# A change to a kernel

A Trainium2 kernel in raw Bass. Each change is traced through the code before it is run; then its result is given, and at the end why.

## The inputs

From the reference program:

~~~python
kernel_name = 'mk_xattn_ffn_d4_seqx_r8_367e93'
~~~

The reference program's inputs, by name, type and shape:

~~~text
x: float32 [4, 512, 128]
ctx_1024: float32 [4, 77, 128]
mask_BxS2_bf1: bool [4, 77]
mask_Bx1xSxS2_fk1: float32 [4, 1, 512, 77]
mask_BxS2_bk0: bool [4, 77]
L0_xattn_Wq: float32 [128, 128]
L0_xattn_bq: float32 [128]
L0_xattn_Wk: float32 [128, 128]
L0_xattn_bk: float32 [128]
L0_xattn_Wv: float32 [128, 128]
L0_xattn_bv: float32 [128]
L0_xattn_Wo: float32 [128, 128]
L0_xattn_bo: float32 [128]
L0_ffn_Wg: float32 [128, 8]
L0_ffn_gamma: float32 [8, 128]
L0_ffn_beta: float32 [8, 128]
L0_ffn_W1: float32 [8, 128, 512]
L0_ffn_b1: float32 [8, 512]
L0_ffn_W2: float32 [8, 512, 128]
L0_ffn_b2: float32 [8, 128]
L1_xattn_ln_x_g: float32 [128]
L1_xattn_ln_x_b: float32 [128]
L1_xattn_ln_l_g: float32 [128]
L1_xattn_ln_l_b: float32 [128]
L1_xattn_qn_g: float32 [64]
L1_xattn_kn_g: float32 [64]
L1_xattn_Wq: float32 [128, 1024]
L1_xattn_Wkv: float32 [128, 2048]
L1_xattn_Wout: float32 [1024, 128]
L1_xattn_bout: float32 [128]
L1_ffn_router_w: float32 [8, 128]
L1_ffn_actor_w1: float32 [50, 128]
L1_ffn_actor_b1: float32 [50]
L1_ffn_actor_w2: float32 [6, 50]
L1_ffn_actor_b2: float32 [6]
L1_ffn_gate_w: float32 [8, 336, 128]
L1_ffn_up_w: float32 [8, 336, 128]
L1_ffn_down_w: float32 [8, 128, 336]
L2_xattn_wq: float32 [128, 128]
L2_xattn_bq: float32 [128]
L2_xattn_wk: float32 [128, 128]
L2_xattn_bk: float32 [128]
L2_xattn_wv: float32 [128, 128]
L2_xattn_bv: float32 [128]
L2_xattn_wo: float32 [128, 128]
L2_xattn_bo: float32 [128]
L2_ffn_P_w: float32 [64, 128]
L2_ffn_U1: float32 [12, 64]
L2_ffn_U2: float32 [12, 64]
L2_ffn_U3: float32 [12, 64]
L2_ffn_W1: float32 [12, 512, 128]
L2_ffn_W2: float32 [12, 128, 512]
L2_ffn_b2: float32 [12, 128]
L3_xattn_ln_gamma: float32 [128]
L3_xattn_ln_beta: float32 [128]
L3_xattn_Wq: float32 [128, 512]
L3_xattn_Wkv: float32 [128, 1024]
L3_xattn_Wout: float32 [512, 128]
L3_ffn_router_w: float32 [128, 8]
L3_ffn_router_b: float32 [8]
L3_ffn_sw1: float32 [128, 256]
L3_ffn_sb1: float32 [256]
L3_ffn_sw2: float32 [256, 128]
L3_ffn_sb2: float32 [128]
L3_ffn_rw1: float32 [8, 128, 256]
L3_ffn_rb1: float32 [8, 256]
L3_ffn_rw2: float32 [8, 256, 128]
L3_ffn_rb2: float32 [8, 128]
~~~

## The kernel

This version passes the check below. Parts that the changes do not touch are left out, as marked.

~~~python
import math
from collections import namedtuple
from contextlib import ExitStack
import concourse.bass as bass
from concourse import mybir
F32 = mybir.dt.float32
F32R = mybir.dt.float32r
U8 = mybir.dt.uint8
U32 = mybir.dt.uint32
ALU = mybir.AluOpType
ACT = mybir.ActivationFunctionType
AX = mybir.AxisListType
P = 128
BATCH, SEQ, KEYS = 4, 512, 77
TILES = BATCH * SEQ // P
TPB = SEQ // P
HALVES = 2
NORM_EPS = 1e-5
VECS = {}
for _name, _n in (("L0_bq", 1), ("L0_bk", 1), ("L2_bq", 1), ("L2_bk", 1), ("L1_xg", 1), ("L1_xb", 1), ("L1_lg", 1), ("L1_lb", 1), ("L1_qg", 1),
                  ("L1_kg", 1), ("L1f_b1", 1), ("L3_g", 1), ("L3_b", 1)):
    VECS[_name] = (sum(n for _, n in VECS.values()), _n)
NVEC = sum(n for _, n in VECS.values())
ROWS = ["L0_bv", "L0_bo", "L1_bout", "L2_bv", "L2_bo", "L3f_rb", "L1f_b2"]
class Core:
    def __init__(self, nc, ctx, dram, layers):
        self.nc, self.ctx, self.dram, self.layers = nc, ctx, dram, layers
        self.ps = ctx.enter_context(nc.psum_tensor("banks", [P, 8, 512], F32))
        self.spread = {tag: nc.dram_tensor(f"spread_{tag}", (P, P), F32).ap() for tag in ("L0f", "L1f", "L3f")}
        self.resid = self.sb(ctx, "resid", [P, TILES, P])
        self.normT = self.sb(ctx, "normT", [P, TILES * P])
        self.norm_high, self.norm_low = (self.sb(ctx, f"norm_{n}", [P, TILES * P], F32R) for n in ("high", "low"))
        self.norm_stage = self.sb(ctx, "norm_stage", [P, HALVES, TPB, P])
        self.norm_small = [{n: self.sb(ctx, f"norm_{n}{i}", [P, *shape]) for n, shape in (
            ("stats", [TILES, 6]), ("mean", [TILES]), ("work", [3, TILES]), ("square", [2, TILES]), ("root", [2, TILES]), ("inverse", [2, TILES]), ("std2", [TILES]))}
            for i in range(2)]
        self.fetched = [self.sb(ctx, f"fetched{i}", [P, 2300]) for i in range(2)]
        self.ident = self.sb(ctx, "ident", [P, P])
        self.vecs = self.sb(ctx, "vecs", [P, NVEC])
        self.rows = self.sb(ctx, "rows", [P, len(ROWS), P])
        self.ctxT = self.sb(ctx, "ctxT", [P, BATCH, KEYS])
        self.head16 = self.sb(ctx, "head16", [P, 16])
        self.pairsum = self.sb(ctx, "pairsum", [P, P])
        self.one = self.sb(ctx, "one", [P, 1])
        self.count12 = self.sb(ctx, "count12", [P, 12])
    def sb(self, ctx, name, shape, dt=F32):
        return ctx.enter_context(self.nc.sbuf_tensor(f"sb_{name}", shape, dt))
    def sem(self, name):
        return self.nc.alloc_semaphore(name)
    def retire(self, before):
        self.nc.clear_and_free_semaphores(self.nc.allocated_since(before))
        self.nc.all_engine_barrier()
    def pair(self, name):
        return [self.sem(f"{name}{u}") for u in range(HALVES)]
    def vec(self, name, i=0):
        at = VECS[name][0] + i
        return self.vecs[:, at:at + 1]
    def row(self, name):
        return self.rows[:, ROWS.index(name), :]
def split_product(pe, out, stationary, moving, start=True, stop=True):
    (sh, sl), (mh, ml) = stationary, moving
# ... lines 62 to 70 stand in the diff
    def __call__(self, ins, base=0):
        self.n += 1
        ins.then_inc(self.sem, 1)
        self.eng.wait_ge(self.sem, base + self.n)
def bcast(ap, dims):
    for i, d in enumerate(dims):
        if d is not None:
            ap = ap.unsqueeze(i + 1)
    shape = [ap.shape[0]] + [s if d is None else d for d, s in zip(dims, ap.shape[1:])]
    return ap.broadcast_to(shape)
def constants(c, norm, fetch):
    nc, d = c.nc, c.dram
    loaded, x_in, built, vecs_in, ident_ready = c.sem("loaded"), c.sem("x_in"), c.sem("built"), c.sem("vecs_in"), c.sem("ident_ready")
    counts = c.ctx.enter_context(nc.sbuf_tensor("counts", [P, 12], mybir.dt.int32))
    early = c.ctx.enter_context(ExitStack())
    made = LatentContext(c, early)
    with nc.Block() as block:
        @block.sync
        def _(sp):
            sp.dma_start(c.resid[:], d["x"]).then_inc(x_in, 16)
            sp.dma_start(c.ctxT[:], d["ctxT"]).then_inc(loaded, 16)
            fetch.sync(sp)
            sp.dma_start(c.rows[:], d["rows"]).then_inc(loaded, 16)
            sp.wait_ge(loaded, 32)
        @block.gpsimd
        def _(pool):
            step = InOrder(pool, built)
            pool.memset(c.ident[:], 0.0)
            pool.memset(c.head16[:], 1.0)
            pool.memset(c.one[:], 1.0)
            pool.memset(c.pairsum[:], 0.0)
            step(pool.iota(counts[:], pattern=[[1, 12]], base=0, channel_multiplier=0))
            pool.tensor_copy(c.count12[:], counts[:])
            pool.affine_select(out=c.ident[:], in_=c.ident[:], compare_op=ALU.not_equal, fill=1.0, base=0,
                               pattern=[[-1, P]], channel_multiplier=1)
            step(pool.affine_select(out=c.head16[:], in_=c.head16[:], compare_op=ALU.is_ge, fill=0.0, base=0,
                                    pattern=[[-8, 16]], channel_multiplier=1))
            step(pool.affine_select(out=c.head16[:], in_=c.head16[:], compare_op=ALU.is_ge, fill=0.0, base=7,
                                    pattern=[[8, 16]], channel_multiplier=-1))
            step(pool.memset(c.pairsum[0:64, 0:64], 1.0))
            step(pool.memset(c.pairsum[64:128, 64:128], 1.0))
            pool.engine_nop().then_inc(ident_ready, 1)
            made.gpsimd(pool)
        @block.tensor
        def _(pe):
            pe.wait_ge(ident_ready, 1)
            made.tensor(pe)
            norm.turn(pe, 0, 1)
            norm.turn(pe, 1, 2)
        @block.scalar
        def _(act):
            made.sync(act)
            act.dma_start(c.vecs[:], d["vecs"]).then_inc(vecs_in, 16)
            made.scalar(act, vecs_in)
            norm.roots(act, 0, 3)
            norm.take(act, 0, 1)
            norm.take(act, 1, 2)
        @block.vector
        def _(dve):
            dve.wait_ge(ident_ready, 1)
            made.vector(dve, vecs_in)
            dve.wait_ge(x_in, 16)
            norm.moments(dve, 0, 3)
            norm.scales(dve, 0, 3)
            norm.normalise(dve, 0)
            norm.normalise(dve, 1)
    return made, early
class Fetch:
    def __init__(self, c, tag, turn, tiles):
        self.tile, self.sem, self.loads, at = {}, {}, [], 0
        for name, shape, loads in tiles:
            size = math.prod(shape[1:])
            view = c.fetched[turn % 2][0:shape[0], at:at + size]
            if len(shape) > 2:
                names = "abc"[:len(shape) - 1]
                view = view.rearrange(f"p ({' '.join(names)}) -> p {' '.join(names)}", **dict(zip(names, shape[1:])))
            self.tile[name] = view
            for part, loaded, source in loads:
                if loaded not in self.sem:
                    self.sem[loaded] = c.sem(f"{tag}_fetched_{loaded}")
# ... lines 151 to 157 left out
class Norm:
    def __init__(self, c, tag, turn, early=3, inner_eps=None, gain=None, shift=None, split=False):
        self.early = early
        self.c, self.split, self.inner_eps, self.gain, self.shift = c, split, inner_eps, gain, shift
# ... lines 162 to 174 left out
        c, at = self.c, slice(first * TPB, last * TPB)
# ... lines 176 to 192 left out
        at = slice(first * TPB, last * TPB)
# ... lines 194 to 196 left out
        at = slice(first * TPB, last * TPB)
# ... lines 198 to 209 left out
    def turn(self, pe, b, bank):
        pe.wait_ge(self.staged, b + 1)
        for t in range(TPB):
            ins = pe.transpose(self.c.ps[:, bank, t * P:(t + 1) * P], self.stage[:, b % HALVES, t, :], self.c.ident[:])
        ins.then_inc(self.turned, 1)
    def take(self, act, b, bank):
        act.wait_ge(self.turned, b + 1)
        out = self.normT[:, b * SEQ:(b + 1) * SEQ]
        if self.gain is None:
            ins = act.activation(out, self.c.ps[:, bank, :], ACT.Copy)
        else:
            ins = act.activation(out, self.c.ps[:, bank, :], ACT.Identity, bias=self.shift, scale=self.gain)
        ins.then_inc(self.ready, 1)
    def part(self, dve, b):
        self.wait(dve, b)
        at = slice(b * SEQ, (b + 1) * SEQ)
        self.step(dve, dve.tensor_copy(self.high[:, at], self.normT[:, at]))
        dve.tensor_tensor(self.low[:, at], self.normT[:, at], self.high[:, at], ALU.subtract).then_inc(self.parted, 1)
    def wait(self, eng, b=BATCH - 1):
# ... lines 229 to 234 left out
def cross_attention(c, norm, fetch, nxt, tag, H, D, score_scale, mask):
    nc, ps = c.nc, c.ps
# ... lines 237 to 240 left out
    GROUPS = H // GROUP
    PROBS = TPB
    biased = split = FB == 1
    on_pe = split and mask == "scaled"
    def masked_on_pe(n):
        return on_pe and n < TILES and n % 2 == 1
    with ExitStack() as ctx:
# ... lines 248 to 250 left out
        kdiag = c.sb(ctx, f"{tag}_kdiag", [P, BATCH, FB, HB, KEYS], F32R if split else F32)
        if split:
            kdiag_low = c.sb(ctx, f"{tag}_kdiag_low", [P, BATCH, FB, HB, KEYS], F32R)
            kT_high, kT_low = (c.sb(ctx, f"{tag}_kT_{n}", [P, FB, BATCH * KEYS], F32R) for n in ("high", "low"))
            q_high, q_low = (c.sb(ctx, f"{tag}_q_{n}", [P, HALVES, SEQ], F32R) for n in ("high", "low"))
# ... lines 256 to 264 left out
        qT = c.sb(ctx, f"{tag}_qT", [P, HALVES, FB, SEQ])
# ... lines 266 to 281 left out
        PV, Y, Q = (6, 7, (6, 6)) if split else (5, 6, (7, 4))
        if split:
            K_AT, V_AT, TURN = (0,), Y, 4
# ... lines 285 to 291 left out
        AHEAD, SCORES_AT = 3, GROUPS - 2 if split else GROUPS
        def later(n, k):
            return 0 <= n + k < TILES
        with nc.Block() as block:
# ... lines 296 to 301 left out
            def _(pool):
# ... lines 303 to 328 left out
                if on_pe:
                    pool.tensor_copy(eye[:], c.ident[:]).then_inc(eye_ready, 1)
                if split:
                    low_keys(0)
                if split:
# ... lines 334 to 336 left out
                if split:
# ... lines 338 to 340 left out
                for n in range(TILES):
                    if split and n % TPB == 2 and n // TPB + 1 < BATCH:
# ... lines 343 to 346 left out
                    if split and n in (3, 6):
# ... lines 348 to 352 left out
            def _(pe):
# ... lines 354 to 362 left out
                def queries(b, j):
                    if j >= 2:
                        pe.wait_ge(q_ready, b * FB + j - 1)
                    pe.matmul(ps[:, Q[j % 2], :], wq[:, j * P:(j + 1) * P], c.normT[:, b * SEQ:(b + 1) * SEQ], start=True, stop=True).then_inc(q_done, 1)
                def wait_scores_read(n):
                    if mask is None or masked_on_pe(n):
                        pe.wait_ge(shifted, n + 1)
                    else:
                        pe.wait_ge(masked, masks_added(n) + 1)
                def scores(n):
                    b, i = n // TPB, n % TPB
                    if i == 0 and split:
                        pe.wait_ge(kdiag_low_ready, b + 1)
                        pe.wait_ge(q_low_ready, b + 1)
                    elif i == 0:
                        pe.wait_ge(q_ready, b * FB + FB)
                    if i == 0:
                        pe.wait_ge(kdiag_ready, (b + 1) * FB)
                    if n > 0:
                        wait_scores_read(n - 1)
                    t = i * P
                    keys = kdiag[:, b:b + 1]
                    if split:
                        high, low = (x[:, b:b + 1].rearrange("p b j (g h) k -> p (b j g) (h k)", g=BANKS) for x in (kdiag, kdiag_low))
                        for g in range(BANKS):
                            last = split_product(pe, ps[:, g, 0:H // BANKS * KEYS], (q_high[:, b % HALVES, t:t + P], q_low[:, b % HALVES, t:t + P]),
                                                 (high[:, g], low[:, g]), stop=not masked_on_pe(n))
                        if masked_on_pe(n):
                            if n == 1:
                                pe.wait_ge(eye_ready, 1)
                            pe.wait_ge(mask_parted, n // 2 + 1)
                            for x in (mask_high, mask_low):
                                for g in range(BANKS):
                                    last = pe.matmul(ps[:, g, 0:H // BANKS * KEYS], eye[:], x[:, n // 2, :], start=False, stop=x is mask_low)
                    else:
                        for j in range(FB):
                            last = pe.matmul(ps[:, j // 2, j % 2 * HB * KEYS:(j % 2 + 1) * HB * KEYS], qT[:, b % HALVES, j, t:t + P],
                                             keys[:, :, j].rearrange("p b h k -> p (b h k)"), start=True, stop=True)
                    last.then_inc(scored, 1)
                def turn(n, g):
                    pe.wait_ge(normed, n * 2 + g * 2 // GROUPS + 1)
                    if g >= 2:
                        pe.wait_ge(turn_read, n * GROUPS + g - 1)
                    for a in range(GROUP):
                        h = g * GROUP + a
                        last = pe.transpose(ps[0:KEYS, TURN + g % 2, a * P:(a + 1) * P], prob[:, n % PROBS, h * KEYS:(h + 1) * KEYS], c.ident[:])
                    last.then_inc(turned, 1)
                def product(n, g):
                    if n == 0 and g == 0 and biased:
                        pe.wait_ge(v_ready, GROUP)
                    pe.wait_ge(turn_read, n * GROUPS + g + 1)
                    for a in range(GROUP):
                        h = g * GROUP + a
                        if FB == 1:
                            last = pe.matmul(ps[a * COLS:(a + 1) * COLS, PV, 0:P], v_all[:, n // TPB, h, :], probT[:, h, :], start=(g == 0), stop=(g == GROUPS - 1))
                        else:
                            last = pe.matmul(ps[h % 2 * D:(h % 2 + 1) * D, PV, h // 2 * P:(h // 2 + 1) * P], v_all[:, n // TPB, h, :], probT[:, h, :], start=True, stop=True)
                    if g == GROUPS - 1:
                        last.then_inc(pv_done, 1)
                def output(n):
                    pe.wait_ge(mixed_ready, n + 1)
                    pe.wait_ge(y_added, n + 1)
                    for j in range(FB):
                        last = pe.matmul(ps[:, Y, 0:P], mixedT[:, j * P:(j + 1) * P], wo[:, j, :], start=(j == 0), stop=(j == FB - 1))
                    last.then_inc(y_done, 1)
                def tile(n):
                    project = list(range(FB)) if n % TPB == 0 and later(n, TPB) else []
                    def next_queries():
                        if project:
                            queries(n // TPB + 1, project.pop(0))
                    early = split and project and n > 0
                    if early:
                        output(n - 1)
                    next_queries()
                    turn(n, 0)
                    next_queries()
                    turn(n, 1)
                    next_queries()
                    if n > 0 and not early:
                        output(n - 1)
                    for g in range(GROUPS):
                        if g > 0 and g + 1 < GROUPS:
# ... lines 445 to 450 stand in the diff
                        scores(n + AHEAD)
                if not biased:
                    pe.wait_ge(v_ready, BATCH)
                norm.wait(pe, 0)
                for j in range(FB):
                    queries(0, j)
                if split:
                    keep_busy(pe, c, TURN, 10)
                for n in range(AHEAD):
                    scores(n)
                    if n == 0 and split:
                        keep_busy(pe, c, TURN, 10)
                    if n == 1:
                        norm.turn(pe, 2, TURN)
                        norm.turn(pe, 3, TURN + 1)
                        if split:
                            keep_busy(pe, c, PV, 12)
                norm.wait(pe)
                for n in range(TILES):
                    tile(n)
                wait_scores_read(TILES - 1)
                nxt.norm.turn(pe, 0, 0)
                output(TILES - 1)
                nxt.norm.turn(pe, 1, 1)
            @block.scalar
            def _(act):
                if biased:
                    act.wait_ge(k_done, 1)
                    act.activation(kT[:, 0, :], ps[:, K_AT[0], 0:BATCH * KEYS], ACT.Identity, bias=c.vec(f"{tag}_bk")).then_inc(kT_ready, 1)
                    act.wait_ge(kT_ready, 1)
                    act.activation(kT_high[:], kT[:], ACT.Copy).then_inc(k_high_ready, 1)
                    if on_pe:
                        fetch.wait(act, "mask")
                        act.activation(mask_raw[:], masks, ACT.Copy, scale=-1e9).then_inc(mask_scaled, 1)
                else:
                    for j in range(FB):
                        act.wait_ge(k_done, j + 1)
                        act.activation(kT[:, j, :], ps[:, K_AT[j], 0:BATCH * KEYS], ACT.Copy).then_inc(kT_ready, 1)
                    for b in range(BATCH):
                        act.wait_ge(v_done, b + 1)
                        act.activation(v_all[:, b].rearrange("k h v -> k (h v)"), ps[0:KEYS, V_AT[b], :], ACT.Copy).then_inc(v_ready, 1)
                norm.roots(act, norm.early, BATCH)
                def queries(b, j):
                    act.wait_ge(q_done, b * FB + j + 1)
                    if biased:
                        act.activation(qT[:, b % HALVES, j, :], ps[:, Q[j % 2], :], ACT.Identity, bias=bq[:], scale=score_scale).then_inc(q_ready, 1)
                    else:
                        act.activation(qT[:, b % HALVES, j, :], ps[:, Q[j % 2], :], ACT.Copy, scale=score_scale).then_inc(q_ready, 1)
                def high_queries(b):
                    act.wait_ge(q_ready, b + 1)
                    act.activation(q_high[:, b % HALVES], qT[:, b % HALVES, 0, :], ACT.Copy).then_inc(q_high_ready, 1)
                def exps(n):
                    act.wait_ge(shifted, n + 1)
                    act.activation(prob[:, n % PROBS, :], prob[:, n % PROBS, :], ACT.Exp).then_inc(exped, 1)
                def group_turned(n, g):
                    act.wait_ge(turned, n * GROUPS + g + 1)
                    act.activation(probT[:, g * GROUP:(g + 1) * GROUP, :].rearrange("k h t -> k (h t)"), ps[0:KEYS, TURN + g % 2, :], ACT.Copy).then_inc(turn_read, 1)
                def mixed(n):
                    act.wait_ge(pv_done, n + 1)
                    act.activation(mixedT[:], ps[:, PV, 0:FB * P], ACT.Copy).then_inc(mixed_ready, 1)
                def tile(n):
                    project = list(range(FB)) if n % TPB == 0 and later(n, TPB) else []
                    for g in range(GROUPS):
                        if project:
                            queries(n // TPB + 1, project.pop(0))
                        if g == SCORES_AT and later(n, 2):
                            exps(n + 2)
                        group_turned(n, g)
                    for j in project:
                        queries(n // TPB + 1, j)
                    mixed(n)
                    if SCORES_AT == GROUPS and later(n, 2):
                        exps(n + 2)
                    if split and n % TPB == 0 and later(n, TPB):
                        high_queries(n // TPB + 1)
                if biased:
                    act.wait_ge(prepared, 1)
                for j in range(FB):
                    queries(0, j)
                if split:
# ... lines 531 to 546 left out
            def _(dve):
                if biased:
                    dve.tensor_scalar(bq[:], c.vec(f"{tag}_bq"), score_scale, None, ALU.mult).then_inc(prepared, 1)
                def spread_keys(b):
                    member = c.head16[:].rearrange("p (a g) -> p g a", g=GROUP) if FB == 1 else c.pairsum[:, 0:P:D].unsqueeze(1)
                    for j in range(FB):
                        dve.wait_ge(k_high_ready if split else kT_ready, j + 1)
                        dve.tensor_tensor(kdiag[:, b, j].rearrange("p (g a) k -> p g a k", g=member.shape[1]),
                                          bcast((kT_high if split else kT)[:, j, b * KEYS:(b + 1) * KEYS], list(member.shape[1:]) + [None]),
                                          bcast(member, [None, None, KEYS]), ALU.mult).then_inc(kdiag_ready, 1)
                norm.moments(dve, norm.early, BATCH)
                if split:
# ... lines 559 to 599 left out
                def add(n):
# ... lines 601 to 604 left out
                    dve.tensor_tensor(x, ps[:, Y, 0:P], x, ALU.add).then_inc(y_added, 1)
# ... lines 606 to 726 left out
class Sampled:
# ... lines 728 to 744 left out
    def tensor(self, pe):
# ... lines 746 to 750 left out
        for b in range(BATCH):
            if b == BATCH - 1:
                pe.wait_ge(self.hid_ready, 1)
            pe.matmul(c.ps[0:self.HID, self.BANKS[b], :], self.a1[:], c.normT[:, b * SEQ:(b + 1) * SEQ], start=True, stop=True).then_inc(self.hid_done, 1)
# ... lines 755 to 760 left out
    def scalar(self, act):
        self.soft.scalar(act)
        for b in range(BATCH):
            act.wait_ge(self.hid_done, b + 1)
            act.activation(self.hid[:, b * SEQ:(b + 1) * SEQ], self.c.ps[0:self.HID, self.BANKS[b], :], ACT.Gelu_apprx_tanh,
# ... lines 766 to 819 left out
def dense_experts(c, norm, fetch, nxt, tag, router_kind, kind, R, F, lag):
    nc, ps = c.nc, c.ps
# ... lines 822 to 828 left out
    FIRST_PART = 2 * SEQ
    with ExitStack() as ctx:
# ... lines 831 to 839 left out
        gate = c.sb(ctx, f"{tag}_gate", [R, HBANKS, SEQ]) if gated else None
        raw = c.sb(ctx, f"{tag}_raw", [R, lag, F, SEQ])
        hid_high, hid_low = (c.sb(ctx, f"{tag}_hid_{n}", [R, SLOTS, F, SEQ], F32R) for n in ("high", "low"))
        weightT, wide = c.sb(ctx, f"{tag}_weightT", [P, P]), c.sb(ctx, f"{tag}_wide", [P, HALVES, TILES * P])
        share, total = c.sb(ctx, f"{tag}_share", [P, HALVES, SEQ]), c.sb(ctx, f"{tag}_summed", [P, BATCH, SEQ])
# ... lines 845 to 855 left out
        with nc.Block() as block:
            @block.sync
            def _(sp):
# ... lines 859 to 866 left out
                def spread(e):
                    if e == HALVES and FIRST == 0:
                        sp.wait_ge(weighed, BATCH)
                    elif e >= HALVES + FIRST:
# ... lines 871 to 888 left out
            def _(pool):
# ... lines 890 to 907 left out
                def add(s):
# ... lines 909 to 912 left out
                    elif s // BATCH > 1:
# ... lines 914 to 928 left out
            def _(pe):
# ... lines 930 to 940 left out
                def hidden(s, f):
# ... lines 942 to 946 left out
                    for m in range(MM):
                        at = slice((m * F + f) * R, (m * F + f + 1) * R)
                        split_product(pe, ps[0:R, n % HBANKS * MM + m, :], (w1_high[:, e % 2, at], w1_low[:, e % 2, at]),
                                      norm.parts(b * SEQ, (b + 1) * SEQ)).then_inc(hid_done, 1)
# ... lines 951 to 966 left out
                def turn_weights():
# ... lines 968 to 970 left out
                    pe.transpose(ps[:, SIDE, 0:P], route.weight[:].rearrange("p n e -> p (n e)"), c.ident[:]).then_inc(weight_turned, 1)
                def turn_back(b):
                    pe.wait_ge(hid_read, STEPS * F)
                    pe.wait_ge(combined, STEPS - 2 * BATCH + b + 1)
                    for t in range(TPB):
                        last = pe.transpose(ps[:, b, t * P:(t + 1) * P], total[:, b, t * P:(t + 1) * P], c.ident[:])
                    last.then_inc(back, 1)
                if folded:
                    keep_busy(pe, c, YBANKS[0], 8)
                    shift(0)
                keep_busy(pe, c, YBANKS[0], 8 if folded else 20 if gated else 10)
# ... lines 982 to 1064 left out
            def _(dve):
# ... lines 1066 to 1082 left out
                def lows(s):
                    for f in range(F):
# ... lines 1085 to 1089 left out
                        elif f % GROUP == GROUP - 1:
                            take_low(n)
                def wait_spread(e, b):
                    if b == 0 and e == FIRST:
                        dve.wait_ge(wide_begun, 16)
                    elif b == (FIRST_PART // SEQ if e == FIRST else 0):
                        dve.wait_ge(wide_in[e % 2], spreads(e) * 16)
                def weigh_first(b):
                    wait_spread(0, b)
                    dve.wait_ge(out_read, BATCH)
                    dve.tensor_tensor(total[:, b, :], total[:, b, :], wide[:, 0, b * SEQ:(b + 1) * SEQ], ALU.mult).then_inc(weighed, 1)
                def combine(s):
# ... lines 1102 to 1107 left out
                    elif e == 0:
                        dve.tensor_scalar(onto, y, bias, None, ALU.add).then_inc(out_read, 1)
                    else:
                        wait_spread(e, b)
                        spread = wide[:, e % 2, b * SEQ:(b + 1) * SEQ]
# ... lines 1113 to 1141 left out
                for s in range(STEPS):
# ... lines 1143 to 1149 left out
                    elif gated and then == STEPS:
# ... lines 1151 to 1170 left out
class LatentContext:
# ... lines 1172 to 1192 left out
    def tensor(self, pe):
        pe.wait_ge(self.staged, 1)
        for b in range(BATCH):
            last = pe.transpose(self.c.ps[:, 0, b * KEYS:(b + 1) * KEYS], self.stage[:, b, :], self.c.ident[0:KEYS, 0:KEYS])
# ... lines 1197 to 1203 left out
    def vector(self, dve, vecs_in):
# ... lines 1205 to 1223 left out
        dve.scalar_tensor_tensor(out=self.negblock[:], in0=self.c.ident[:, 0:TPB], scalar=-1.0, in1=self.c.ident[:, 64:64 + TPB],
# ... lines 1225 to 1236 left out
def latent_attention(c, norm, fetch, nxt, made):
    nc, ps = c.nc, c.ps
# ... lines 1239 to 1241 left out
    KL, Q, NKL, NQL, V4, SUM, Y, MT, KC, NKC, VC = range(11)
# ... lines 1243 to 1245 left out
    for turn in range(TURNS + 1):
        extra = {0: KC, 1: NKC, 2: VC}.get(turn % BATCH)
        SIDES += [(kind, of) for kind, of, there in (
            (SUM, turn - 1, turn > 0), (Q, turn + 2, turn + 2 < TURNS), (V4, turn + 1, turn + 1 < TURNS),
            (extra, turn // BATCH + 1, extra is not None and turn // BATCH + 1 < PAIRS and turn < TURNS),
            (KL, turn + 3, turn + 3 < TURNS), (NKL, turn + 2, turn + 2 < TURNS), (Y, turn - 1, turn > 0), (NQL, turn + 2, turn + 2 < TURNS),
            (MT, turn + 1, turn + 1 < TURNS)) if there]
    BY_DVE = (KL, NKL, Y, MT)
    with ExitStack() as ctx:
# ... lines 1255 to 1257 left out
        k_raw, q_raw = c.sb(ctx, "L1_k_raw", [P, 2, SEQ]), c.sb(ctx, "L1_q_raw", [P, SEQ])
        k_sq, q_sq = c.sb(ctx, "L1_k_sq", [P, SEQ]), c.sb(ctx, "L1_q_sq", [P, SEQ])
        k_sq_parts, q_sq_parts = ([c.sb(ctx, f"L1_{x}_sq_{n}", [P, SEQ], F32R) for n in ("high", "low")] for x in "kq")
        pairsum = c.sb(ctx, "L1_pairsum", [P, P], F32R)
        k_inv, q_inv = (c.sb(ctx, f"L1_{n}", [P, SEQ]) for n in ("k_inv", "q_inv"))
        k_high, k_low, q_high, q_low = (c.sb(ctx, f"L1_{n}", [P, BATCH, SEQ], F32R) for n in ("k_high", "k_low", "q_high", "q_low"))
# ... lines 1264 to 1267 left out
        lead = c.sb(ctx, "L1_lead", [P, 2, SEQ], F32R)
        probT, total = c.sb(ctx, "L1_probT", [P, CHUNKS, 2, SEQ]), c.sb(ctx, "L1_total", [P, 2, 2, SEQ])
        rsum, mixedT = fetch.tile["rsum"], c.sb(ctx, "L1_mixedT", [P, SEQ])
# ... lines 1271 to 1284 left out
        O, SIDE, ELSEWHERE = ps[:, 6, :], 7, {MT: None, KC: 4, NKC: 4, VC: 4, V4: 5, Y: 6, KL: 6}
# ... lines 1286 to 1306 left out
        with nc.Block() as block:
# ... lines 1308 to 1360 left out
            def _(pe):
# ... lines 1362 to 1371 left out
                def use_side(kind, of):
# ... lines 1373 to 1377 left out
                    elif kind == KL and of == 3:
                        wait_read(pe, KL, 2)
                    elif kind == KL and of > 3:
                        pe.wait_ge(mixed_ready, of - 3)
                    elif n >= len(EARLY) and kind == V4:
                        pe.wait_ge(bound_read, of * CHUNKS + 2)
                    elif n >= len(EARLY) and kind in (KC, NKC, VC):
                        pe.wait_ge(bound_read, ((of - 1) * BATCH + (KC, NKC, VC).index(kind) + 1) * CHUNKS + 2)
                    if kind == KL:
# ... lines 1387 to 1390 left out
                        last = project(out, p, 1, norm.parts(b * SEQ, (b + 1) * SEQ))
                    elif kind == Q:
                        last = project(out, p, 0, norm.parts(b * SEQ, (b + 1) * SEQ))
                    elif kind == NKL:
                        pe.wait_ge(k_sq_parted, of + 1)
                        last = sum_squares(out, k_sq_parts)
                    elif kind == NQL:
                        pe.wait_ge(q_sq_parted, of + 1)
                        last = sum_squares(out, q_sq_parts)
                    elif kind == V4:
                        for k in range(TPB):
                            t = b * SEQ + k * P
                            last = pe.matmul(out[:, k * P:(k + 1) * P], c.normT[:, t:t + P], wv[:, p, :], start=True, stop=True)
                    elif kind == SUM:
                        pe.wait_ge(summed, of + 1)
                        last = halves(out, lambda h: made.all_one[:], lambda h: total[:, of % 2, h, :])
                    elif kind == Y:
# ... lines 1408 to 1412 left out
                    elif kind == MT:
# ... lines 1414 to 1416 left out
                        last = halves(out[:, 0:P], lambda h: made.top_wide[:, HEAD[h]], lambda h: c.ident[:])
                    elif kind == KC:
                        pe.wait_ge(w_parted, of + 1)
                        last = project(out[:, 0:BATCH * KEYS], of, 1, (made.cT_high[:], made.cT_low[:]))
                    elif kind == NKC:
# ... lines 1422 to 1479 left out
                def product(turn, k):
                    p, b = turn // BATCH, turn % BATCH
                    pe.wait_ge(exped, turn * CHUNKS + k + 1)
                    if k == 0 and turn > 0:
                        pe.wait_ge(mixed_ready, turn)
                        wait_read(pe, Y, turn - 1)
                    elif k == 0:
# ... lines 1487 to 1511 left out
                keep_busy(pe, c, 0, 12)
# ... lines 1513 to 1533 left out
                keep_busy(pe, c, 0, 12)
                for turn in range(TURNS):
# ... lines 1536 to 1566 left out
                    if turn > 0:
                        use_side(Y, turn - 1)
# ... lines 1569 to 1582 left out
                use_side(Y, TURNS - 1)
# ... lines 1584 to 1709 left out
            def _(dve):
# ... lines 1711 to 1764 left out
                def add_result(turn):
                    wait_side(dve, Y, turn)
                    b = turn % BATCH
                    x = c.resid[:, b * TPB:(b + 1) * TPB, :]
                    dve.tensor_tensor(x, side(Y, turn).rearrange("p (t d) -> p t d", t=TPB), x, ALU.add).then_inc(dve_read, 1)
# ... lines 1770 to 1796 left out
                for turn in range(TURNS):
# ... lines 1798 to 1824 left out
                    if turn == TURNS - 2:
                        wait_read(dve, Y, turn - 1)
# ... lines 1827 to 1843 left out
                wait_read(dve, Y, TURNS - 1)
def mixture_addressed(c, norm, fetch, nxt):
    nc, ps, tag = c.nc, c.ps, "L2f"
# ... lines 1847 to 1851 left out
    with ExitStack() as ctx:
# ... lines 1853 to 1881 left out
        with nc.Block() as block:
# ... lines 1883 to 1930 left out
            def _(pe):
                fetch.wait(pe, "small")
                for b in range(BATCH):
                    if b == 2:
                        keep_busy(pe, c, 0, 10)
# ... lines 1936 to 1938 left out
                    pe.matmul(ps[0:ADDR, 2 + b, :], pw[:], c.normT[:, b * SEQ:(b + 1) * SEQ], start=True, stop=True).then_inc(addr_done, 1)
# ... lines 1940 to 1944 left out
                keep_busy(pe, c, 0, 20)
# ... lines 1946 to 1948 left out
                def turn(n):
# ... lines 1950 to 1952 left out
                    for f in range(FB):
                        last = pe.transpose(ps[:, TURN + n % 2, f * P:(f + 1) * P], hid[:, n, f * P:(f + 1) * P], c.ident[:])
# ... lines 1955 to 1962 left out
                for n in range(TILES):
                    if n in turn_weights:
# ... lines 1965 to 1967 left out
                        for t in range(TPB):
                            last = pe.transpose(ps[0:L, SIDE + b % 2, t * P:(t + 1) * P], weight[:, 2, b * TPB + t, :], c.ident[:])
# ... lines 1970 to 2000 left out
            def _(act):
                norm.roots(act, norm.early, BATCH)
                for b in range(BATCH):
# ... lines 2004 to 2007 left out
                    act.activation(addr[:, b * SEQ:(b + 1) * SEQ], ps[0:ADDR, 2 + b, :], ACT.Copy).then_inc(addr_ready, 1)
# ... lines 2009 to 2011 left out
                for b in range(BATCH):
                    act.wait_ge(wT_done, b + 1)
                    act.activation(weightT[:, b * SEQ:(b + 1) * SEQ], ps[0:L, SIDE + b % 2, :], ACT.Copy).then_inc(wT_ready, 1)
# ... lines 2015 to 2132 left out
def program(nc, dram, out, layers=(0, 8)):
    with ExitStack() as ctx:
# ... lines 2135 to 2141 left out
        fetches = [Fetch(c, tag, i, tiles) for i, (tag, tiles) in enumerate((
# ... lines 2143 to 2145 left out
            ("L1", [("first", [P, 2, P], [(None, "first", weights[:, 0, 0:2])]), ("values", [P, 8, P], [(None, "values", weights[:, :, 2])]),
                    ("rsum", [P, SEQ], [])]),
# ... lines 2148 to 2156 left out
        norms = [
            Norm(c, "L0", 0),
            Norm(c, "L0f", 1, inner_eps=1e-6, split=True),
            Norm(c, "L1", 2, early=2, inner_eps=1e-5, gain=c.vec("L1_lg"), shift=c.vec("L1_lb"), split=True),
            Norm(c, "L1f", 3, early=2, split=True),
            Norm(c, "L2", 4, early=2),
            Norm(c, "L2f", 5, split=True),
            Norm(c, "L3", 6, inner_eps=1e-5, gain=c.vec("L3_g"), shift=c.vec("L3_b")),
            Norm(c, "L3f", 7, split=True),
# ... lines 2166 to 2207 left out
    both = lambda n: np.concatenate([a[f"L3_ffn_s{n}"][None], a[f"L3_ffn_r{n}"]])
# ... lines 2209 to 2236 left out
def kernel(**inputs):
# ... lines 2238 to 2245 left out
    return done.results[0]["out"].transpose(1, 0, 2).reshape(BATCH, SEQ, P)
~~~

## The check

Each version is built for the chip and then run in the instruction-level simulator with its race detector on. The run must end, and the outputs must be finite and agree with the reference within bounds. A version can fail by a data race, a semaphore race, a deadlock, NaN or inf, wrong values, a read of memory that it has not written, or a refusal by the build. The simulator fills memory that was never written with NaN and refuses most reads of bytes that still belong to an earlier tile.

## Change 1, to the kernel above

~~~diff
--- before.py
+++ after.py
@@ -62,9 +62,9 @@
     pe.matmul(out, sl, mh, start=start, stop=False)
     pe.matmul(out, sh, ml, start=False, stop=False)
     return pe.matmul(out, sh, mh, start=False, stop=stop)
-def keep_busy(pe, c, bank, n):
+def keep_busy(pe, c, bank, n, at=0):
     for _ in range(n):
-        pe.matmul(c.ps[:, bank, 0:P], c.ident[:], c.ident[:], start=True, stop=True)
+        pe.matmul(c.ps[:, bank, at:at + P], c.ident[:], c.ident[:], start=True, stop=True)
 class InOrder:
     def __init__(self, eng, sem):
         self.eng, self.sem, self.n = eng, sem, 0
@@ -445,6 +445,8 @@
                             turn(n, g + 1)
                         if g == SCORES_AT and later(n, AHEAD):
                             scores(n + AHEAD)
+                        elif g == SCORES_AT and split:
+                            keep_busy(pe, c, Y, 5, SEQ - P)
                         product(n, g)
                         next_queries()
                     if SCORES_AT == GROUPS and later(n, AHEAD):
~~~

### Trace

1. The diff, hunk by hunk.
 - Hunk 1: `keep_busy` gains `at=0` and writes `c.ps[:, bank, at:at + P]`. Old callers keep columns 0:128.
 - Hunk 2: in the PE `tile(n)` of `cross_attention`, a new `elif g == SCORES_AT and split` calls `keep_busy(pe, c, Y, 5, SEQ - P)`. It adds five matmuls into bank Y, columns 384:512. No semaphore is waited on or incremented.

2. Hunk 1. Calls such as `keep_busy(pe, c, TURN, 10)` and `keep_busy(pe, c, 0, 20)` give no `at`, so their output is unchanged. The new slice is 384:512 of 512 fp32 columns, 128 wide, ending exactly at the 2 KiB bank's end. Both operands are `c.ident` in SBUF, fp32, 128 by 128, and PSUM is the legal target. `ident` is written in `constants`, and `ident_ready` gates the first PE use. This closes legality, bounds and unwritten input.

3. When does the branch run? `split` means FB == 1, with `PV, Y, Q = (6, 7, (6, 6))`. The `if` takes g == SCORES_AT while `later(n, 3)` holds, so with TILES = 16 it holds for n = 0..12. The `elif` takes n = 13, 14, 15. SCORES_AT = GROUPS - 2. The definition of GROUP is left out, but `head16` has 16 heads, and one bank of 512 columns holding `GROUP` transposes of 128 gives GROUP = 4. So GROUPS = 4 and the branch is at g = 2. A non-split layer has SCORES_AT == GROUPS and never enters it.

4. Do the matmuls destroy a value in bank 7? `output` writes `ps[:, Y, 0:P]`, and `add` reads `ps[:, Y, 0:P]`. The new columns 384:512 do not overlap. The `start=True` of these matmuls, whose outputs span all 128 partitions, clears the written bits of the whole bank over all quadrants, but not its data. With FB = 1 the next `output` is one matmul with start and stop, so no partial sum is open in bank 7. The product group open in bank 6 from g = 0 is in another bank and keeps its bits. Values therefore close.

5. Who else may be using bank 7 at that moment? Take n = 13. `early` is false, since 13 % 4 is 1. PE issues `turn(13, 0)`, `turn(13, 1)`, then `output(12)`, which ends with `last.then_inc(y_done, 1)`. VectorE's `add(12)` then executes `dve.tensor_tensor(x, ps[:, Y, 0:P], x, ALU.add).then_inc(y_added, 1)`. The PE wait covering that read is `pe.wait_ge(y_added, n + 1)` in `output(n)`. `output(13)` is issued in tile 14, after the new matmuls of tile 13. The wait inside `output(12)` needs y_added at 13, and the first `output(0)` already needs 1, so it covers the preceding add, not `add(12)`.

6. Could another wait order `add(12)` before the new writes? Between `output(12)` and g = 2, PE meets `turn(13, 2)` and `turn(13, 3)` with `normed` >= 28 and `turn_read` >= 53 and 54, plus `product(13, 0)` and `product(13, 1)` on `turn_read` 53 and 54. `turn_read` comes from ScalarE's `group_turned`, whose only printed wait is on `turned`. ACT's `exps(15)` stands at ACT's g = 2, after both of those increments. None waits on `y_added`. `normed` 28 belongs to the probabilities of tile 13, whose exp ran in ACT tile 11. The increment's place relative to `add(12)` is in left-out lines. Nothing printed makes it follow `add(12)`, and tile 13's probabilities do not depend on `output(12)`.

7. Do disjoint columns suffice? The Trainium skill's PSUM page says that TensorE writing while VectorE reads the same bank and quadrant collides even at disjoint columns, and that the bank must be guarded by semaphore. Both accesses span all 128 partitions, so all four quadrants are shared. PE issue order after `output(12)` orders PE writes only and says nothing of VectorE's read.

8. The other trips. n = 14: `output(13)` then five writes, with `add(13)` unawaited until `output(14)`. n = 15: `output(14)` then five writes, with `add(14)` unawaited until the final `output(15)`. The same gap appears three times. After the last tile, `output(TILES - 1)` follows the new writes on PE, so `add(15)` is safe. Semaphore counts are unchanged, so no deadlock arises.

9. Weighing. Values, bounds and counts close. The fault met first is the unordered pair in tile 13: the fill matmuls in bank 7 against VectorE's `add(12)` read of bank 7. Only an unseen order, with the second `normed` increment after the add, could close it. The forecast is a PSUM bank conflict reported as a data race.

Verdict before the run: it fails with a data race (chance of passing: 27 in 100).

### Result

The version failed with a data race.

~~~text
PsumBankConflict: PSUM bank conflict (core 0): PE WRITE(banks) and the earlier DVE READ(banks) both use PSUM bank 7, partitions 0-31, and nothing orders them: the earlier instruction is DVE instruction #187 and engine PE is only synchronized with DVE instructions through #184.
Prior Instruction I-1791 : DVE TensorTensor wait:S[L0_y_done]>=13 out=[dt.float32@sb_resid_set+1536:[[2048, 128], [1, 128]]] in=[dt.float32@banks_set+3584:[[4096, 128], [1, 128]], dt.float32@sb_resid_set+1536:[[2048, 128], [1, 128]]] op=AluOpType.add  update:S[L0_y_added]++1
Current Instruction I-1197 :  PE Matmult out=[dt.float32@banks_set+3968:[[4096, 128], [1, 128]]] in=[dt.float32@sb_ident_set:[[128, 128], [1, 128]], dt.float32@sb_ident_set:[[128, 128], [1, 128]]] start_tensor_calc=True stop_tensor_calc=True tile_size=(128, 128) tile_position=(0, 0) 
~~~

## Trying a fix

Steps 5 to 8 found this. DVE #187, waiting `L0_y_done` >= 13 and reading residual offset 1536 = 12 * 128, is `add(12)`; PE's columns 384:512 are at 3968 - 3584 = 384 in bank 7. PE knows only DVE #184. Supply `y_added` >= n + 1 before each fill.

~~~diff
--- before.py
+++ after.py
@@ -447,4 +447,5 @@
                             scores(n + AHEAD)
                         elif g == SCORES_AT and split:
+                            pe.wait_ge(y_added, n + 1)
                             keep_busy(pe, c, Y, 5, SEQ - P)
                         product(n, g)
~~~

The wait is the one `output(n)` already uses against `add(n - 1)`: 14, 15 and 16 for tiles 13, 14 and 15. It orders each fill after the bank 7 read. No count changes. The new risk is a deadlock if left-out VectorE lines put `add(n - 1)` behind later PE work. That is unlikely, because `output(n - 1)`, all scores and all four turns of the tile are issued before the wait. Chance of passing: 93 in 100.

The patched version passed the check.

The pass confirms that `y_added` >= n + 1 orders the fills behind the bank 7 reads, and it shows no deadlock, the risk that the forecast weighed on left-out VectorE lines; the patched version was not run on a chip. The patch cures the fault and keeps the bank, the columns and the count of five. It gives up the overlap of `add(n - 1)` with the fill and with `product(n, 2)` behind it.

## Why change 1 failed

The deciding rule is the Trainium skill's PSUM page: guard by bank × quadrant, because disjoint columns still collide. Before the change PE wrote bank 7 in these tiles only in `output`, behind `pe.wait_ge(y_added, n + 1)`.

A chip would be harmed if the accesses overlap: the same page measures `PSUM_COLLISION` and mostly wrong read data for a TensorE write with a VectorE read (this kernel not run on a chip).

The trace in hindsight. Steps 5 to 7 decided it, and they hold. Step 3 inferred GROUP = 4 from printed shapes, and step 6 left open the order in left-out lines; the message closes that doubt for tile 13. The conflicts that step 8 names for tiles 14 and 15 were not reached by the failing run; the patched version puts the same wait before all three fills.

To carry over. When filler matmuls are added to a PSUM bank that another engine reads or writes, look for a wait already passed by PE that covers that engine's latest access to the bank in any quadrant that the fill writes; unused columns and `start=True` give no protection.
